# A change to a kernel

A Trainium2 kernel in Tile for eight cores. Each change is traced through the code before it is run; then its result is given, and at the end why.

## The inputs

From the reference program:

~~~python
kernel_name = 'mk_conv_attn_hybrid_d2_conv_nchw128_cc7736'
~~~

The reference program's inputs, by name, type and shape, before any split over the cores:

~~~text
x: bfloat16 [32, 128, 32, 32]
L0_conv_weight: bfloat16 [128, 128, 3, 3]
L0_conv_bias: bfloat16 [128]
L1_attn_ln_weight: bfloat16 [128]
L1_attn_ln_bias: bfloat16 [128]
L1_ffn_router_w: bfloat16 [128, 8]
L1_ffn_router_b: bfloat16 [8]
L1_ffn_expert_w: bfloat16 [8, 128, 128]
L1_ffn_expert_b: bfloat16 [8, 128]
~~~

## The kernel

This version passes the check below.

~~~python
import math
from contextlib import nullcontext
from concourse import bass, mybir
from concourse.libnrt import CoreAddress, get_dma_mask_from_physical
from concourse.masks import make_identity
from concourse.replica_groups import logical_to_physical_core_id
ACTF = mybir.ActivationFunctionType
ALU = mybir.AluOpType
AX = mybir.AxisListType
F32 = mybir.dt.float32
BF16 = mybir.dt.bfloat16
LN2 = math.log(2.0)
PSB = {"S": 2, "pa": 2, "c": 1, "m": 1}
def input_shard_spec():
    return {"x": (("core_a", "core_b", "hbm"), None, None, None)}
def kernel(tc, ins, outs):
    nc = tc.nc
    PE, ACT, DVE, POOL, SP = nc.tensor, nc.scalar, nc.vector, nc.gpsimd, nc.sync
    NI = 4
    out = outs[0]
    out_v = out[:, :, :, :].rearrange("(r i) c h w -> i c r (h w)", i=NI)
    def bc(ap, shape):
        return ap.broadcast_to(shape)
    with (
        tc.sbuf_pool(name="const", bufs=1) as cp,
        tc.sbuf_pool(name="big", bufs=2) as bp,
        tc.sbuf_pool(name="mid", bufs=2) as mp,
        tc.sbuf_pool(name="small", bufs=3) as sp,
        tc.tile_pool(name="dram", bufs=4, space=bass.MemoryType.DRAM) as dp,
        tc.psum_pool(name="ps", bufs=1) as pp,
    ):
        ACT.preload_act_table_set("natural_log_exp_and_others")
        xr = cp.tile([128, NI, 1024], BF16, name="xr")
        def load_x(i):
            SP.dma_start(out=xr[:, i, :], in_=ins["x"][i].rearrange("c h w -> c (h w)"))
        load_x(0)
        wf = cp.tile([128, 128, 9], BF16, name="wf")
        ACT.dma_start(out=wf[:], in_=ins["L0_conv_weight"][:, :, :, :].rearrange("f c i j -> f c (i j)"))
        ident = cp.tile([128, 128], BF16, name="ident")
        make_identity(nc, ident[:])
        grp = cp.tile([128, 128], F32, name="grp")
        POOL.memset(grp[:], 0.25)
        g3 = grp[:].rearrange("p (a b) -> p a b", b=4)
        POOL.affine_select(out=g3, in_=g3, compare_op=ALU.is_ge, fill=0.0, base=0, pattern=[[-4, 32], [0, 4]], channel_multiplier=1)
        POOL.affine_select(out=g3, in_=g3, compare_op=ALU.is_ge, fill=0.0, base=3, pattern=[[4, 32], [0, 4]], channel_multiplier=-1)
        cbias = {}
        for v in (1e-5, 18 * LN2, 1e-6):
            t = cp.tile([128, 1], F32, name="c%d" % len(cbias))
            POOL.memset(t[:], float(v))
            cbias[v] = t
        xps = []
        for k in range(2):
            t = cp.tile([128, 3, 34, 32], BF16, name="xp%d" % k)
            DVE.memset(t[:, :, 0, :], 0.0)
            DVE.memset(t[:, :, 33, :], 0.0)
            DVE.memset(t[:, 0, :, 0:1], 0.0)
            DVE.memset(t[:, 2, :, 31:32], 0.0)
            xps.append(t)
        rows = {}
        for nm, key, n in (("cb", "L0_conv_bias", 128), ("lw", "L1_attn_ln_weight", 128), ("lb", "L1_attn_ln_bias", 128), ("rb", "L1_ffn_router_b", 8)):
            t = cp.tile([128, n], BF16, name=nm)
            ACT.dma_start(out=t[:], in_=ins[key][:].unsqueeze(0).broadcast_to([128, n]))
            rows[nm] = t
        for i in range(1, NI):
            load_x(i)
        we = cp.tile([128, 8, 128], BF16, name="we")
        ACT.dma_start(out=we[:], in_=ins["L1_ffn_expert_w"][:, :, :].rearrange("e d c -> d e c"))
        rw = cp.tile([128, 8], BF16, name="rw")
        ACT.dma_start(out=rw[:], in_=ins["L1_ffn_router_w"][:, :])
        evs = []
        for k in range(2):
            t = cp.tile([128, 7, 1024], BF16, name="ev%d" % k)
            (DVE if k else POOL).memset(t[:], 0.0)
            evs.append(t)
        gcount = [0]
        st = [dict(parts=[]) for _ in range(NI)]
        def group_norm(imgs):
            n = len(imgs)
            gs = sp.tile([128, n, 2, 6], F32, name="gs%d" % n, bufs=1)
            mv = sp.tile([128, n, 2], F32, name="mv%d" % n, bufs=1)
            for k, i in enumerate(imgs):
                for h in range(2):
                    DVE.bn_stats(out=gs[:, k, h, :], in_=xr[:, i, 512 * h : 512 * h + 512])
                DVE.bn_aggr(out=mv[:, k, :], in_=gs[:, k].rearrange("p a b -> p (a b)"))
            sq = sp.tile([128, n], F32, name="sq%d" % n, bufs=1)
            DVE.tensor_tensor(out=sq[:], in0=mv[:, :, 0], in1=mv[:, :, 0], op=ALU.mult)
            DVE.tensor_tensor(out=mv[:, :, 1], in0=mv[:, :, 1], in1=sq[:], op=ALU.add)
            pg = pp.tile([128, n, 2], F32, name="pg", tag="m", bufs=1)
            PE.matmul(pg[:].rearrange("p a b -> p (a b)"), grp[:], mv[:].rearrange("p a b -> p (a b)"))
            gm = sp.tile([128, n, 2], F32, name="gm%d" % n, bufs=1)
            DVE.tensor_copy(out=gm[:], in_=pg[:])
            gv = sp.tile([128, n], F32, name="gv%d" % n, bufs=1)
            DVE.tensor_tensor(out=gv[:], in0=gm[:, :, 0], in1=gm[:, :, 0], op=ALU.mult)
            DVE.tensor_tensor(out=gv[:], in0=gm[:, :, 1], in1=gv[:], op=ALU.subtract)
            gl = sp.tile([128, n], F32, name="gl%d" % n, bufs=1)
            ACT.activation(gl[:], gv[:], ACTF.Ln, bias=cbias[1e-5][:])
            gr = sp.tile([128, n], F32, name="gr%d" % n, bufs=1)
            ACT.activation(gr[:], gl[:], ACTF.Exp, scale=-0.5)
            gb = sp.tile([128, n], F32, name="gb%d" % n, bufs=1)
            DVE.scalar_tensor_tensor(out=gb[:], in0=gm[:, :, 0], scalar=-1.0, in1=gr[:], op0=ALU.mult, op1=ALU.mult)
            for k, i in enumerate(imgs):
                st[i].update(gsc=gr[:, k : k + 1], gbi=gb[:, k : k + 1])
        def ln_stats(src, n, pre):
            bs = sp.tile([128, n, 6], F32, name=pre + "bs")
            mv = sp.tile([128, n, 2], F32, name=pre + "mv")
            for b in range(n):
                DVE.bn_stats(out=bs[:, b, :], in_=src[:, b, :])
                DVE.bn_aggr(out=mv[:, b, :], in_=bs[:, b, :])
            return mv
        def rstd_of(mv, n, eps, pre):
            lv = sp.tile([128, n], F32, name=pre + "lv")
            ACT.activation(lv[:], mv[:, :, 1], ACTF.Ln, bias=cbias[eps][:])
            r = sp.tile([128, n], F32, name=pre + "r")
            ACT.activation(r[:], lv[:], ACTF.Exp, scale=-0.5)
            return r
        def a_conv(i, tag):
            d = st[i]
            xp = xps[i % 2]
            x3 = xr[:, i, :].rearrange("p (h w) -> p h w", w=32)
            for eng, j, o0, i0, n in ((DVE, 1, 0, 0, 32), (POOL, 0, 1, 0, 31), (DVE, 2, 0, 1, 31)):
                last = eng.tensor_scalar(out=xp[:, j, 1:33, o0 : o0 + n], in0=x3[:, :, i0 : i0 + n], scalar1=d["gsc"], scalar2=d["gbi"], op0=ALU.mult, op1=ALU.add)
            t = mp.tile([128, 8, 128], F32, name="t", bufs=3)
            bs = sp.tile([128, 8, 6], F32, name="abs")
            mv = sp.tile([128, 8, 2], F32, name="amv")
            for h in range(2):
                pc = pp.tile([128, 4, 128], F32, name="pc", tag=tag, bufs=PSB[tag])
                for k in range(4):
                    b = 4 * h + k
                    PE.matmul(pc[:, k, :], xr[:, i, 128 * b : 128 * b + 128], ident[:], start=True, stop=False)
                    for tap in (1, 4, 7, 2, 5, 8, 0, 3, 6):
                        ti, tj = divmod(tap, 3)
                        PE.matmul(pc[:, k, :], xp[:, tj, 4 * b + ti : 4 * b + ti + 4, :].rearrange("p a b -> p (a b)"), wt[:, tap, :], start=False, stop=(tap == 6))
                DVE.tensor_tensor(out=t[:, 4 * h : 4 * h + 4, :], in0=pc[:], in1=bc(rows["cb"][:].unsqueeze(1), [128, 4, 128]), op=ALU.add)
                for b in range(4 * h, 4 * h + 4):
                    DVE.bn_stats(out=bs[:, b, :], in_=t[:, b, :])
                    DVE.bn_aggr(out=mv[:, b, :], in_=bs[:, b, :])
            d.update(t=t, mv=mv)
            return last
        def a_chain(i):
            d = st[i]
            t, mv = d["t"], d["mv"]
            lv = sp.tile([128, 2, 8], F32, name="alv")
            DVE.tensor_scalar(out=lv[:, 0, :], in0=mv[:, :, 1], scalar1=1e-5, scalar2=None, op0=ALU.add)
            DVE.scalar_tensor_tensor(out=lv[:, 1, :], in0=lv[:, 0, :], scalar=1e-24 / 128, in1=mv[:, :, 1], op0=ALU.mult, op1=ALU.max)
            lq = sp.tile([128, 2, 8], F32, name="alq")
            ACT.activation(lq[:], lv[:], ACTF.Ln, scale=2.0**36)
            rs = sp.tile([128, 2, 8], F32, name="ars")
            ACT.activation(rs[:], lq[:], ACTF.Exp, scale=-0.5, bias=cbias[18 * LN2][:])
            rstd, xs = rs[:, 0, :], rs[:, 1, :]
            nmu = sp.tile([128, 8], F32, name="nmu")
            DVE.tensor_scalar(out=nmu[:], in0=mv[:, :, 0], scalar1=-1.0, scalar2=None, op0=ALU.mult)
            xb = sp.tile([128, 8], F32, name="xb")
            DVE.tensor_tensor(out=xb[:], in0=nmu[:], in1=xs, op=ALU.mult)
            xn = mp.tile([128, 8, 128], BF16, name="xn", bufs=1)
            z = mp.tile([128, 8, 128], BF16, name="z")
            zab = mp.tile([128, 8, 2, 128], BF16, name="zab")
            for b in range(5, 8):
                ACT.activation(xn[:, b, :], t[:, b, :], ACTF.Identity, scale=xs[:, b : b + 1], bias=xb[:, b : b + 1])
            for b in range(5):
                DVE.tensor_scalar(out=xn[:, b, :], in0=t[:, b, :], scalar1=mv[:, b, 0:1], scalar2=xs[:, b : b + 1], op0=ALU.subtract, op1=ALU.mult)
            pt = pp.tile([128, 8, 128], BF16, name="pt", tag="S", bufs=2)
            for b in range(8):
                PE.transpose(pt[:, b, :], xn[:, b, :], ident[:])
            xnT = mp.tile([128, 1024], BF16, name="xnT")
            ACT.copy(xnT[:], pt[:].rearrange("p a b -> p (a b)"))
            nM = sp.tile([128, 8], F32, name="nM")
            DVE.tensor_tensor(out=nM[:], in0=xs, in1=xs, op=ALU.mult)
            DVE.scalar_tensor_tensor(out=nM[:], in0=nM[:], scalar=-2.0, in1=mv[:, :, 1], op0=ALU.mult, op1=ALU.mult)
            eM = sp.tile([128, 2, 8], F32, name="eM")
            ACT.activation(eM[:, 0, :], nM[:], ACTF.Exp, scale=-1.0)
            ACT.activation(eM[:, 1, :], nM[:], ACTF.Exp, scale=1.0)
            rA = sp.tile([128, 8], F32, name="rA")
            DVE.tensor_tensor(out=rA[:], in0=rstd, in1=eM[:, 0, :], op=ALU.mult)
            for b in range(8):
                POOL.tensor_scalar(out=z[:, b, :], in0=t[:, b, :], scalar1=nmu[:, b : b + 1], scalar2=rstd[:, b : b + 1], op0=ALU.add, op1=ALU.mult)
            for b in range(8):
                POOL.tensor_scalar(out=zab[:, b, 0, :], in0=t[:, b, :], scalar1=nmu[:, b : b + 1], scalar2=rA[:, b : b + 1], op0=ALU.add, op1=ALU.mult)
            POOL.tensor_tensor(out=t[:], in0=t[:], in1=bc(rows["lb"][:].unsqueeze(1), [128, 8, 128]), op=ALU.add)
            d.update(xnT=xnT, nM=nM, eM=eM, z=z, zab=zab, tb=t)
        def stage_b(i):
            d = st[i]
            E = bp.tile([128, 8, 1024], BF16, name="E")
            rsum = sp.tile([128, 8], F32, name="rsum")
            ri = sp.tile([128, 8], F32, name="ri")
            xnT = d["xnT"]
            for m in range(8):
                ps = pp.tile([128, 1024], F32, name="ps", tag="S", bufs=2)
                for h in range(2):
                    PE.matmul(ps[:, 512 * h : 512 * h + 512], xnT[:, 128 * m : 128 * m + 128], xnT[:, 512 * h : 512 * h + 512])
                ACT.activation(E[:, m, :], ps[:], ACTF.Exp, scale=2.0 / 128, bias=d["nM"][:, m : m + 1], accum_out=rsum[:, m : m + 1])
                if m % 2 == 1:
                    DVE.reciprocal(out=ri[:, m - 1 : m + 1], in_=rsum[:, m - 1 : m + 1])
                    for b in (m - 1, m):
                        DVE.tensor_scalar(out=d["zab"][:, b, 1, :], in0=d["z"][:, b, :], scalar1=ri[:, b : b + 1], scalar2=-0.1, op0=ALU.mult, op1=ALU.mult)
            sA = sp.tile([128, 8], F32, name="sA")
            DVE.scalar_tensor_tensor(out=sA[:], in0=ri[:], scalar=-0.1, in1=d["eM"][:, 1, :], op0=ALU.mult, op1=ALU.mult)
            d.update(E=E, sA=sA)
        def c_av(i, b0, n):
            d = st[i]
            E, z, zab, sA = d["E"], d["z"], d["zab"], d["sA"]
            u = mp.tile([128, n, 128], F32, name="u%d" % n, tag="u", bufs=1)
            y = mp.tile([128, n, 128], F32, name="y%d" % n, tag="y", bufs=2)
            bs = sp.tile([128, n, 6], F32, name="cbs%d" % n)
            mv = sp.tile([128, n, 2], F32, name="cmv%d" % n)
            for p in range(n // 2):
                pa = pp.tile([128, 2, 2, 128], F32, name="pa", tag="pa", bufs=2)
                for k in range(2):
                    q = 2 * p + k
                    nb = b0 + q
                    for m in range(8):
                        PE.matmul(pa[:, k].rearrange("p a b -> p (a b)"), E[:, m, 128 * nb : 128 * nb + 128], zab[:, m].rearrange("p a b -> p (a b)"), start=(m == 0), stop=False)
                    PE.matmul(pa[:, k, 1, :], ident[:], z[:, nb, :], start=False, stop=True)
                    ACT.activation(u[:, q, :], pa[:, k, 0, :], ACTF.Copy, scale=sA[:, nb : nb + 1])
                yl = DVE.tensor_tensor(out=y[:, 2 * p : 2 * p + 2, :], in0=pa[:, :, 1, :], in1=u[:, 2 * p : 2 * p + 2, :], op=ALU.add)
                for q in (2 * p, 2 * p + 1):
                    DVE.bn_stats(out=bs[:, q, :], in_=y[:, q, :])
                    DVE.bn_aggr(out=mv[:, q, :], in_=bs[:, q, :])
            d["parts"].append(dict(b0=b0, n=n, y=y, mv=mv))
            return yl
        def c_chain(i, part, dma=True):
            d = st[i]
            pd = d["parts"][part]
            b0, n, y, mv = pd["b0"], pd["n"], pd["y"], pd["mv"]
            r2 = rstd_of(mv, n, 1e-6, "c%d" % n)
            nb2 = sp.tile([128, n], F32, name="nb2%d" % n)
            DVE.scalar_tensor_tensor(out=nb2[:], in0=mv[:, :, 0], scalar=-1.0, in1=r2[:], op0=ALU.mult, op1=ALU.mult)
            o = mp.tile([128, n, 128], BF16, name="o%d" % n, tag="o", bufs=2)
            t2b = mp.tile([128, n, 128], BF16, name="t2b%d" % n, tag="t2b", bufs=1)
            bs = sp.tile([128, n, 6], F32, name="ebs%d" % n)
            mv3 = sp.tile([128, n, 2], F32, name="emv%d" % n)
            w = min(n, 4)
            for h in range(n // w):
                sl = slice(w * h, w * h + w)
                for b in range(w * h, w * h + w):
                    ACT.activation(o[:, b, :], y[:, b, :], ACTF.Identity, scale=r2[:, b : b + 1], bias=nb2[:, b : b + 1])
                DVE.tensor_tensor(out=o[:, sl, :], in0=o[:, sl, :], in1=bc(rows["lw"][:].unsqueeze(1), [128, w, 128]), op=ALU.mult)
                DVE.tensor_tensor(out=t2b[:, sl, :], in0=o[:, sl, :], in1=d["tb"][:, b0 + w * h : b0 + w * h + w, :], op=ALU.add)
                for b in range(w * h, w * h + w):
                    DVE.bn_stats(out=bs[:, b, :], in_=t2b[:, b, :])
                    DVE.bn_aggr(out=mv3[:, b, :], in_=bs[:, b, :])
            r3 = rstd_of(mv3, n, 1e-5, "e%d" % n)
            pt = pp.tile([128, n, 128], BF16, name="pt2", tag="m", bufs=1)
            for b in range(n):
                PE.transpose(pt[:, b, :], t2b[:, b, :], ident[:])
            t2T = mp.tile([128, n, 128], BF16, name="t2T%d" % n, tag="t2T")
            ACT.copy(t2T[:], pt[:])
            pl = pp.tile([128, n, 8], F32, name="pl", tag="m", bufs=1)
            for b in range(n):
                PE.matmul(pl[:, b, :], t2T[:, b, :], rwh[:], start=True, stop=False)
                PE.matmul(pl[:, b, :], t2T[:, b, :], rwl[:], start=False, stop=True)
            S8 = [128, n, 8]
            r3b = bc(r3[:].unsqueeze(2), S8)
            l = sp.tile(S8, F32, name="l%d" % n)
            for b in range(n):
                DVE.scalar_tensor_tensor(out=l[:, b, :], in0=pl[:, b, :], scalar=r3[:, b : b + 1], in1=rbt[:], op0=ALU.mult, op1=ALU.add)
            mx = sp.tile(S8, F32, name="mx%d" % n)
            for b in range(n):
                DVE.max(out=mx[:, b, :], in_=l[:, b, :])
            dl = sp.tile([128, n, 9], F32, name="dl%d" % n)
            DVE.tensor_tensor(out=dl[:, :, 0:8], in0=l[:], in1=bc(mx[:, :, 0:1], S8), op=ALU.subtract)
            DVE.tensor_tensor(out=dl[:, :, 8:9], in0=mx[:, :, 1:2], in1=mx[:, :, 0:1], op=ALU.subtract)
            el = sp.tile([128, n, 9], F32, name="el%d" % n)
            ACT.activation(el[:], dl[:], ACTF.Exp)
            k1 = sp.tile(S8, F32, name="k1%d" % n)
            DVE.tensor_tensor(out=k1[:], in0=l[:], in1=bc(mx[:, :, 1:2], S8), op=ALU.is_ge)
            den = sp.tile([128, n, 1], F32, name="den%d" % n)
            DVE.tensor_scalar(out=den[:], in0=el[:, :, 8:9], scalar1=1.0, scalar2=None, op0=ALU.add)
            DVE.reciprocal(out=den[:], in_=den[:])
            DVE.tensor_tensor(out=k1[:], in0=k1[:], in1=el[:, :, 0:8], op=ALU.mult)
            g = sp.tile([128, 2, 8, 8], BF16, name="g%d" % n, bufs=2)
            if n < 8:
                POOL.memset(g[:], 0.0)
            DVE.tensor_tensor(out=k1[:], in0=k1[:], in1=bc(den[:], S8), op=ALU.mult)
            DVE.tensor_tensor(out=g[:, 0, :n, :], in0=k1[:], in1=r3b, op=ALU.mult)
            DVE.tensor_copy(out=g[:, 1, :n, :], in_=k1[:])
            pgt = pp.tile([128, 128], BF16, name="pgt", tag="m", bufs=1)
            PE.transpose(pgt[:], g[:].rearrange("p a b e -> p (a b e)"), ident[:])
            gT = sp.tile([128, 128], BF16, name="gT")
            gl = DVE.tensor_copy(out=gT[:], in_=pgt[:])
            gbc = bp.tile([128, 8, n, 128], BF16, name="gbc%d" % n, tag="gbc")
            if dma:
                gd = dp.tile([8, n, 128], BF16, name="gd%d" % n)
                SP.dma_start(out=gd[:, :, :].rearrange("e b t -> b e t"), in_=gT[0 : 8 * n, :])
                for h in range(2):
                    gl = SP.dma_start(out=gbc[:, 4 * h : 4 * h + 4].rearrange("p a b t -> p (a b t)"), in_=gd[4 * h : 4 * h + 4, :, :].rearrange("e b t -> (e b t)").unsqueeze(0).broadcast_to([128, 4 * n * 128]))
            pd.update(g=g, gT=gT, gbc=gbc, t2T=t2T, dma=dma)
            return gl
        def gather(ev, ob, N):
            with tc.collective(replica_groups=[list(range(8))], shared_outs=[ev[:]], sems=1, alternate_barrier_sems=True) as cc:
                for arm in tc.SwitchCoreId([mybir.EngineType.Pool], n=256):
                    r = arm.logical % 8
                    base = arm.logical - r
                    phys = [logical_to_physical_core_id(base + k, arm.node_id_4) for k in range(8)]
                    masks = [get_dma_mask_from_physical(phys[k], phys[0]) for k in range(8)]
                    if r == 0:
                        cc.wait_entry_barrier(synchronizes=[ev[:]])
                        cc.wait_inc(cc.sems[0], sum(bin(m).count("1") for m in masks[1:]), acquire=[ev[:]], expected_ns=4000)
                    else:
                        dst = CoreAddress.from_physical(phys[0])
                        cc.remote_dma(ev[:, r - 1, :N], ob[:], remote_sem=cc.sems[0], pid=dst.pnc, routing_id=dst.rid, dma_engine_mask=masks[r])
        def stage_d(i, part, ptag="c", zg_after=None, out_after=None):
            pd = st[i]["parts"][part]
            b0, n, gbc, gT, g = pd["b0"], pd["n"], pd["gbc"], pd["gT"], pd["g"]
            t2T = pd["t2T"][:].rearrange("p a b -> p (a b)")
            N = 128 * n
            gb = gbc[:].rearrange("p e b t -> p e (b t)")
            w = min(N, 512)
            with tc.issue_after(zg_after.ins) if zg_after is not None else nullcontext():
                for e in range(0, 8, 2):
                    if not pd["dma"]:
                        pb = pp.tile([128, 2, N], F32, name="pb", tag="S", bufs=2)
                        for k in range(2):
                            for b in range(n):
                                PE.matmul(pb[:, k, 128 * b : 128 * b + 128], bc(g[:, 0, b, e + k : e + k + 1], [128, 128]), ident[:])
                        DVE.tensor_tensor(out=gb[:, e, :], in0=pb[:, 0, :], in1=t2T, op=ALU.mult)
                        ACT.copy(gb[:, e + 1, :], pb[:, 1, :])
                        DVE.tensor_tensor(out=gb[:, e + 1, :], in0=t2T, in1=gb[:, e + 1, :], op=ALU.mult)
                    elif e == 6:
                        for k in range(2):
                            POOL.tensor_tensor(out=gb[:, e + k, :], in0=t2T, in1=gb[:, e + k, :], op=ALU.mult)
                    else:
                        DVE.tensor_tensor(out=gb[:, e : e + 2, :], in0=bc(t2T.unsqueeze(1), [128, 2, N]), in1=gb[:, e : e + 2, :], op=ALU.mult)
            ob = mp.tile([128, N], BF16, name="ob%d" % n, tag="ob")
            for h in range(N // w):
                pf = pp.tile([128, w], F32, name="pf%d" % w, tag=ptag, bufs=PSB[ptag])
                hs = slice(w * h, w * h + w)
                PE.matmul(pf[:], ident[:], t2T[:, hs], start=True, stop=False, skip_group_check=True)
                for k in range(w // 128):
                    PE.matmul(pf[:, 128 * k : 128 * k + 128], bsel[:, 4 * h + k, :], gT[:], start=False, stop=False, skip_group_check=True)
                for e in range(8):
                    PE.matmul(pf[:], wec[:, e, :], gb[:, e, hs], start=False, stop=(e == 7), skip_group_check=True)
                ACT.copy(ob[:, hs], pf[:])
            cols = slice(128 * b0, 128 * b0 + N)
            ev = evs[gcount[0] % len(evs)]
            gcount[0] += 1
            gather(ev, ob, N)
            with tc.issue_after(out_after.ins) if out_after is not None else nullcontext():
                SP.dma_start(out=out_v[i][:, 0, cols], in_=ob[:])
                SP.dma_start(out=out_v[i][:, 1:8, cols], in_=ev[:, :, :N])
        group_norm([0])
        wt = cp.tile([128, 9, 128], BF16, name="wt")
        for t0 in range(0, 9, 8):
            n = min(8, 9 - t0)
            pw = pp.tile([128, 8, 128], BF16, name="pw", tag="S", bufs=2)
            for k in range(n):
                PE.transpose(pw[:, k, :], wf[:, :, t0 + k], ident[:])
            ACT.copy(wt[:, t0 : t0 + n, :], pw[:, :n, :])
        last = a_conv(0, "pa")
        a_chain(0)
        with tc.issue_after(last.ins):
            group_norm([1, 2, 3])
        stage_b(0)
        a_conv(1, "pa")
        a_chain(1)
        with tc.issue_after(last.ins):
            o128 = cp.tile([128, 128], BF16, name="o128")
            POOL.memset(o128[:], 1.0 / 128)
            wec = cp.tile([128, 8, 128], BF16, name="wec")
            for h in range(2):
                pm = pp.tile([128, 4, 128], F32, name="pm", tag="m", bufs=1)
                PE.matmul(pm[:].rearrange("p a b -> p (a b)"), o128[:], we[:, 4 * h : 4 * h + 4, :].rearrange("p a b -> p (a b)"))
                DVE.tensor_tensor(out=wec[:, 4 * h : 4 * h + 4, :], in0=we[:, 4 * h : 4 * h + 4, :], in1=pm[:], op=ALU.subtract)
            pm = pp.tile([128, 8], F32, name="pm", tag="m", bufs=1)
            PE.matmul(pm[:], o128[:], rw[:])
            rwc = cp.tile([128, 8], F32, name="rwc")
            rwh = cp.tile([128, 8], BF16, name="rwh")
            rwl = cp.tile([128, 8], BF16, name="rwl")
            DVE.tensor_tensor(out=rwc[:], in0=rw[:], in1=pm[:], op=ALU.subtract)
            DVE.tensor_copy(out=rwh[:], in_=rwc[:])
            DVE.tensor_tensor(out=rwl[:], in0=rwc[:], in1=rwh[:], op=ALU.subtract)
            tie = cp.tile([128, 8], F32, name="tie")
            POOL.iota(tie[:], [[1, 8]], base=0, channel_multiplier=0, allow_small_or_imprecise_dtypes=True)
            rbt = cp.tile([128, 8], F32, name="rbt")
            DVE.scalar_tensor_tensor(out=rbt[:], in0=tie[:], scalar=-1e-7, in1=rows["rb"][:], op0=ALU.mult, op1=ALU.add)
            bsel = cp.tile([128, 8, 128], BF16, name="bsel")
            POOL.memset(bsel[:], 0.0)
            for b in range(8):
                SP.dma_start(out=bsel[64 + 8 * b : 72 + 8 * b, b, :], in_=ins["L1_ffn_expert_b"][:, :])
        stage_b(1)
        c_av(0, 0, 8)
        c_chain(0, 0)
        a_conv(2, "c")
        a_chain(2)
        stage_b(2)
        y1 = c_av(1, 0, 8)
        q1 = c_chain(1, 0)
        a_conv(3, "c")
        a_chain(3)
        stage_d(0, 0, zg_after=y1, out_after=q1)
        stage_b(3)
        c_av(2, 0, 8)
        q2 = c_chain(2, 0)
        c_av(3, 0, 4)
        y3 = c_av(3, 4, 4)
        stage_d(1, 0, zg_after=y3, out_after=q2)
        q3 = c_chain(3, 0)
        g3 = c_chain(3, 1, dma=False)
        stage_d(2, 0, zg_after=y3, out_after=q3)
        stage_d(3, 0, "pa", zg_after=g3)
        stage_d(3, 1, "pa")
~~~

## The check

Each version is built for the chip and then run in the instruction-level simulator with its race detector on. The run must end, and the outputs must be finite and agree with the reference within bounds. A version can fail by a data race, a semaphore race, a deadlock, NaN or inf, wrong values, a read of memory that it has not written, or a refusal by the build. The simulator fills memory that was never written with NaN and refuses most reads of bytes that still belong to an earlier tile. Tile gives a tile its slot at its first write; tiles of one tag take their slots in the order in which the code first writes them, while other ready work may be reordered; a deadlock over slots is found when the kernel is built.

## Change 1, to the kernel above

~~~diff
--- before.py
+++ after.py
@@ -10,7 +10,7 @@
 F32 = mybir.dt.float32
 BF16 = mybir.dt.bfloat16
 LN2 = math.log(2.0)
-PSB = {"S": 2, "pa": 2, "c": 1, "m": 1}
+PSB = {"S": 2, "pa": 3, "m": 1}
 def input_shard_spec():
     return {"x": (("core_a", "core_b", "hbm"), None, None, None)}
 def kernel(tc, ins, outs):
@@ -74,29 +74,33 @@
             evs.append(t)
         gcount = [0]
         st = [dict(parts=[]) for _ in range(NI)]
-        def group_norm(imgs):
-            n = len(imgs)
-            gs = sp.tile([128, n, 2, 6], F32, name="gs%d" % n, bufs=1)
-            mv = sp.tile([128, n, 2], F32, name="mv%d" % n, bufs=1)
+        def group_norm(imgs, on_act):
+            n, nm = len(imgs), imgs[0]
+            mv = sp.tile([128, n, 2], F32, name="mv%d" % nm, bufs=1)
             for k, i in enumerate(imgs):
-                for h in range(2):
-                    DVE.bn_stats(out=gs[:, k, h, :], in_=xr[:, i, 512 * h : 512 * h + 512])
-                DVE.bn_aggr(out=mv[:, k, :], in_=gs[:, k].rearrange("p a b -> p (a b)"))
-            sq = sp.tile([128, n], F32, name="sq%d" % n, bufs=1)
-            DVE.tensor_tensor(out=sq[:], in0=mv[:, :, 0], in1=mv[:, :, 0], op=ALU.mult)
-            DVE.tensor_tensor(out=mv[:, :, 1], in0=mv[:, :, 1], in1=sq[:], op=ALU.add)
+                if on_act:
+                    junk = mp.tile([128, 1024], BF16, name="junk", tag="xn", bufs=1)
+                    ACT.activation(junk[:], xr[:, i, :], ACTF.Identity, scale=1.0 / 1024, accum_out=mv[:, k, 0:1])
+                    ACT.activation(junk[:], xr[:, i, :], ACTF.Square, scale=1.0 / 32, accum_out=mv[:, k, 1:2])
+                else:
+                    gs = sp.tile([128, 2, 6], F32, name="gs%d" % nm, bufs=1)
+                    for h in range(2):
+                        DVE.bn_stats(out=gs[:, h, :], in_=xr[:, i, 512 * h : 512 * h + 512])
+                    DVE.bn_aggr(out=mv[:, k, :], in_=gs[:].rearrange("p a b -> p (a b)"))
+                    DVE.scalar_tensor_tensor(out=mv[:, k, 1:2], in0=mv[:, k, 0:1], scalar=mv[:, k, 0:1], in1=mv[:, k, 1:2], op0=ALU.mult, op1=ALU.add)
+            yield
             pg = pp.tile([128, n, 2], F32, name="pg", tag="m", bufs=1)
             PE.matmul(pg[:].rearrange("p a b -> p (a b)"), grp[:], mv[:].rearrange("p a b -> p (a b)"))
-            gm = sp.tile([128, n, 2], F32, name="gm%d" % n, bufs=1)
+            gm = sp.tile([128, n, 2], F32, name="gm%d" % nm, bufs=1)
             DVE.tensor_copy(out=gm[:], in_=pg[:])
-            gv = sp.tile([128, n], F32, name="gv%d" % n, bufs=1)
+            gv = sp.tile([128, n], F32, name="gv%d" % nm, bufs=1)
             DVE.tensor_tensor(out=gv[:], in0=gm[:, :, 0], in1=gm[:, :, 0], op=ALU.mult)
             DVE.tensor_tensor(out=gv[:], in0=gm[:, :, 1], in1=gv[:], op=ALU.subtract)
-            gl = sp.tile([128, n], F32, name="gl%d" % n, bufs=1)
+            gl = sp.tile([128, n], F32, name="gl%d" % nm, bufs=1)
             ACT.activation(gl[:], gv[:], ACTF.Ln, bias=cbias[1e-5][:])
-            gr = sp.tile([128, n], F32, name="gr%d" % n, bufs=1)
+            gr = sp.tile([128, n], F32, name="gr%d" % nm, bufs=1)
             ACT.activation(gr[:], gl[:], ACTF.Exp, scale=-0.5)
-            gb = sp.tile([128, n], F32, name="gb%d" % n, bufs=1)
+            gb = sp.tile([128, n], F32, name="gb%d" % nm, bufs=1)
             DVE.scalar_tensor_tensor(out=gb[:], in0=gm[:, :, 0], scalar=-1.0, in1=gr[:], op0=ALU.mult, op1=ALU.mult)
             for k, i in enumerate(imgs):
                 st[i].update(gsc=gr[:, k : k + 1], gbi=gb[:, k : k + 1])
@@ -113,29 +117,31 @@
             r = sp.tile([128, n], F32, name=pre + "r")
             ACT.activation(r[:], lv[:], ACTF.Exp, scale=-0.5)
             return r
-        def a_conv(i, tag):
+        def a_conv(i):
             d = st[i]
             xp = xps[i % 2]
             x3 = xr[:, i, :].rearrange("p (h w) -> p h w", w=32)
             for eng, j, o0, i0, n in ((DVE, 1, 0, 0, 32), (POOL, 0, 1, 0, 31), (DVE, 2, 0, 1, 31)):
-                last = eng.tensor_scalar(out=xp[:, j, 1:33, o0 : o0 + n], in0=x3[:, :, i0 : i0 + n], scalar1=d["gsc"], scalar2=d["gbi"], op0=ALU.mult, op1=ALU.add)
+                eng.tensor_scalar(out=xp[:, j, 1:33, o0 : o0 + n], in0=x3[:, :, i0 : i0 + n], scalar1=d["gsc"], scalar2=d["gbi"], op0=ALU.mult, op1=ALU.add)
             t = mp.tile([128, 8, 128], F32, name="t", bufs=3)
             bs = sp.tile([128, 8, 6], F32, name="abs")
             mv = sp.tile([128, 8, 2], F32, name="amv")
+            d.update(t=t, mv=mv)
             for h in range(2):
-                pc = pp.tile([128, 4, 128], F32, name="pc", tag=tag, bufs=PSB[tag])
+                pc = pp.tile([128, 4, 128], F32, name="pc", tag="pa", bufs=3)
                 for k in range(4):
                     b = 4 * h + k
                     PE.matmul(pc[:, k, :], xr[:, i, 128 * b : 128 * b + 128], ident[:], start=True, stop=False)
                     for tap in (1, 4, 7, 2, 5, 8, 0, 3, 6):
                         ti, tj = divmod(tap, 3)
-                        PE.matmul(pc[:, k, :], xp[:, tj, 4 * b + ti : 4 * b + ti + 4, :].rearrange("p a b -> p (a b)"), wt[:, tap, :], start=False, stop=(tap == 6))
+                        PE.matmul(pc[:, k, :], xp[:, tj, 4 * b + ti : 4 * b + ti + 4, :].rearrange("p a b -> p (a b)"), w["wt"][:, tap, :], start=False, stop=(tap == 6))
+                    if k < 3:
+                        yield
                 DVE.tensor_tensor(out=t[:, 4 * h : 4 * h + 4, :], in0=pc[:], in1=bc(rows["cb"][:].unsqueeze(1), [128, 4, 128]), op=ALU.add)
                 for b in range(4 * h, 4 * h + 4):
                     DVE.bn_stats(out=bs[:, b, :], in_=t[:, b, :])
                     DVE.bn_aggr(out=mv[:, b, :], in_=bs[:, b, :])
-            d.update(t=t, mv=mv)
-            return last
+                yield
         def a_chain(i):
             d = st[i]
             t, mv = d["t"], d["mv"]
@@ -158,11 +164,6 @@
                 ACT.activation(xn[:, b, :], t[:, b, :], ACTF.Identity, scale=xs[:, b : b + 1], bias=xb[:, b : b + 1])
             for b in range(5):
                 DVE.tensor_scalar(out=xn[:, b, :], in0=t[:, b, :], scalar1=mv[:, b, 0:1], scalar2=xs[:, b : b + 1], op0=ALU.subtract, op1=ALU.mult)
-            pt = pp.tile([128, 8, 128], BF16, name="pt", tag="S", bufs=2)
-            for b in range(8):
-                PE.transpose(pt[:, b, :], xn[:, b, :], ident[:])
-            xnT = mp.tile([128, 1024], BF16, name="xnT")
-            ACT.copy(xnT[:], pt[:].rearrange("p a b -> p (a b)"))
             nM = sp.tile([128, 8], F32, name="nM")
             DVE.tensor_tensor(out=nM[:], in0=xs, in1=xs, op=ALU.mult)
             DVE.scalar_tensor_tensor(out=nM[:], in0=nM[:], scalar=-2.0, in1=mv[:, :, 1], op0=ALU.mult, op1=ALU.mult)
@@ -176,6 +177,12 @@
             for b in range(8):
                 POOL.tensor_scalar(out=zab[:, b, 0, :], in0=t[:, b, :], scalar1=nmu[:, b : b + 1], scalar2=rA[:, b : b + 1], op0=ALU.add, op1=ALU.mult)
             POOL.tensor_tensor(out=t[:], in0=t[:], in1=bc(rows["lb"][:].unsqueeze(1), [128, 8, 128]), op=ALU.add)
+            yield
+            pt = pp.tile([128, 8, 128], BF16, name="pt", tag="S", bufs=2)
+            for b in range(8):
+                PE.transpose(pt[:, b, :], xn[:, b, :], ident[:])
+            xnT = mp.tile([128, 1024], BF16, name="xnT")
+            ACT.copy(xnT[:], pt[:].rearrange("p a b -> p (a b)"))
             d.update(xnT=xnT, nM=nM, eM=eM, z=z, zab=zab, tb=t)
         def stage_b(i):
             d = st[i]
@@ -192,6 +199,8 @@
                     DVE.reciprocal(out=ri[:, m - 1 : m + 1], in_=rsum[:, m - 1 : m + 1])
                     for b in (m - 1, m):
                         DVE.tensor_scalar(out=d["zab"][:, b, 1, :], in0=d["z"][:, b, :], scalar1=ri[:, b : b + 1], scalar2=-0.1, op0=ALU.mult, op1=ALU.mult)
+                if m < 7:
+                    yield
             sA = sp.tile([128, 8], F32, name="sA")
             DVE.scalar_tensor_tensor(out=sA[:], in0=ri[:], scalar=-0.1, in1=d["eM"][:, 1, :], op0=ALU.mult, op1=ALU.mult)
             d.update(E=E, sA=sA)
@@ -203,7 +212,7 @@
             bs = sp.tile([128, n, 6], F32, name="cbs%d" % n)
             mv = sp.tile([128, n, 2], F32, name="cmv%d" % n)
             for p in range(n // 2):
-                pa = pp.tile([128, 2, 2, 128], F32, name="pa", tag="pa", bufs=2)
+                pa = pp.tile([128, 2, 2, 128], F32, name="pa", tag="pa", bufs=3)
                 for k in range(2):
                     q = 2 * p + k
                     nb = b0 + q
@@ -211,12 +220,16 @@
                         PE.matmul(pa[:, k].rearrange("p a b -> p (a b)"), E[:, m, 128 * nb : 128 * nb + 128], zab[:, m].rearrange("p a b -> p (a b)"), start=(m == 0), stop=False)
                     PE.matmul(pa[:, k, 1, :], ident[:], z[:, nb, :], start=False, stop=True)
                     ACT.activation(u[:, q, :], pa[:, k, 0, :], ACTF.Copy, scale=sA[:, nb : nb + 1])
+                    if k == 0:
+                        yield
                 yl = DVE.tensor_tensor(out=y[:, 2 * p : 2 * p + 2, :], in0=pa[:, :, 1, :], in1=u[:, 2 * p : 2 * p + 2, :], op=ALU.add)
                 for q in (2 * p, 2 * p + 1):
                     DVE.bn_stats(out=bs[:, q, :], in_=y[:, q, :])
                     DVE.bn_aggr(out=mv[:, q, :], in_=bs[:, q, :])
+                if p < n // 2 - 1:
+                    yield
             d["parts"].append(dict(b0=b0, n=n, y=y, mv=mv))
-            return yl
+            d["yl"] = yl
         def c_chain(i, part, dma=True):
             d = st[i]
             pd = d["parts"][part]
@@ -228,31 +241,33 @@
             t2b = mp.tile([128, n, 128], BF16, name="t2b%d" % n, tag="t2b", bufs=1)
             bs = sp.tile([128, n, 6], F32, name="ebs%d" % n)
             mv3 = sp.tile([128, n, 2], F32, name="emv%d" % n)
-            w = min(n, 4)
-            for h in range(n // w):
-                sl = slice(w * h, w * h + w)
-                for b in range(w * h, w * h + w):
+            nw = min(n, 4)
+            for h in range(n // nw):
+                sl = slice(nw * h, nw * h + nw)
+                for b in range(nw * h, nw * h + nw):
                     ACT.activation(o[:, b, :], y[:, b, :], ACTF.Identity, scale=r2[:, b : b + 1], bias=nb2[:, b : b + 1])
-                DVE.tensor_tensor(out=o[:, sl, :], in0=o[:, sl, :], in1=bc(rows["lw"][:].unsqueeze(1), [128, w, 128]), op=ALU.mult)
-                DVE.tensor_tensor(out=t2b[:, sl, :], in0=o[:, sl, :], in1=d["tb"][:, b0 + w * h : b0 + w * h + w, :], op=ALU.add)
-                for b in range(w * h, w * h + w):
+                DVE.tensor_tensor(out=o[:, sl, :], in0=o[:, sl, :], in1=bc(rows["lw"][:].unsqueeze(1), [128, nw, 128]), op=ALU.mult)
+                DVE.tensor_tensor(out=t2b[:, sl, :], in0=o[:, sl, :], in1=d["tb"][:, b0 + nw * h : b0 + nw * h + nw, :], op=ALU.add)
+                for b in range(nw * h, nw * h + nw):
                     DVE.bn_stats(out=bs[:, b, :], in_=t2b[:, b, :])
                     DVE.bn_aggr(out=mv3[:, b, :], in_=bs[:, b, :])
             r3 = rstd_of(mv3, n, 1e-5, "e%d" % n)
+            yield
             pt = pp.tile([128, n, 128], BF16, name="pt2", tag="m", bufs=1)
             for b in range(n):
                 PE.transpose(pt[:, b, :], t2b[:, b, :], ident[:])
-            t2T = mp.tile([128, n, 128], BF16, name="t2T%d" % n, tag="t2T")
+            t2T = mp.tile([128, n, 128], BF16, name="t2T%d" % n, tag="t2T", bufs=4)
             ACT.copy(t2T[:], pt[:])
+            yield
             pl = pp.tile([128, n, 8], F32, name="pl", tag="m", bufs=1)
             for b in range(n):
-                PE.matmul(pl[:, b, :], t2T[:, b, :], rwh[:], start=True, stop=False)
-                PE.matmul(pl[:, b, :], t2T[:, b, :], rwl[:], start=False, stop=True)
+                PE.matmul(pl[:, b, :], t2T[:, b, :], w["rwh"][:], start=True, stop=False)
+                PE.matmul(pl[:, b, :], t2T[:, b, :], w["rwl"][:], start=False, stop=True)
             S8 = [128, n, 8]
             r3b = bc(r3[:].unsqueeze(2), S8)
             l = sp.tile(S8, F32, name="l%d" % n)
             for b in range(n):
-                DVE.scalar_tensor_tensor(out=l[:, b, :], in0=pl[:, b, :], scalar=r3[:, b : b + 1], in1=rbt[:], op0=ALU.mult, op1=ALU.add)
+                DVE.scalar_tensor_tensor(out=l[:, b, :], in0=pl[:, b, :], scalar=r3[:, b : b + 1], in1=w["rbt"][:], op0=ALU.mult, op1=ALU.add)
             mx = sp.tile(S8, F32, name="mx%d" % n)
             for b in range(n):
                 DVE.max(out=mx[:, b, :], in_=l[:, b, :])
@@ -273,6 +288,8 @@
             DVE.tensor_tensor(out=k1[:], in0=k1[:], in1=bc(den[:], S8), op=ALU.mult)
             DVE.tensor_tensor(out=g[:, 0, :n, :], in0=k1[:], in1=r3b, op=ALU.mult)
             DVE.tensor_copy(out=g[:, 1, :n, :], in_=k1[:])
+            pd.update(g=g, t2T=t2T, dma=dma)
+            yield
             pgt = pp.tile([128, 128], BF16, name="pgt", tag="m", bufs=1)
             PE.transpose(pgt[:], g[:].rearrange("p a b e -> p (a b e)"), ident[:])
             gT = sp.tile([128, 128], BF16, name="gT")
@@ -283,8 +300,7 @@
                 SP.dma_start(out=gd[:, :, :].rearrange("e b t -> b e t"), in_=gT[0 : 8 * n, :])
                 for h in range(2):
                     gl = SP.dma_start(out=gbc[:, 4 * h : 4 * h + 4].rearrange("p a b t -> p (a b t)"), in_=gd[4 * h : 4 * h + 4, :, :].rearrange("e b t -> (e b t)").unsqueeze(0).broadcast_to([128, 4 * n * 128]))
-            pd.update(g=g, gT=gT, gbc=gbc, t2T=t2T, dma=dma)
-            return gl
+            pd.update(gT=gT, gbc=gbc, gl=gl)
         def gather(ev, ob, N):
             with tc.collective(replica_groups=[list(range(8))], shared_outs=[ev[:]], sems=1, alternate_barrier_sems=True) as cc:
                 for arm in tc.SwitchCoreId([mybir.EngineType.Pool], n=256):
@@ -298,13 +314,13 @@
                     else:
                         dst = CoreAddress.from_physical(phys[0])
                         cc.remote_dma(ev[:, r - 1, :N], ob[:], remote_sem=cc.sems[0], pid=dst.pnc, routing_id=dst.rid, dma_engine_mask=masks[r])
-        def stage_d(i, part, ptag="c", zg_after=None, out_after=None):
+        def stage_d(i, part, zg_after=None, out_after=None, pool=True):
             pd = st[i]["parts"][part]
             b0, n, gbc, gT, g = pd["b0"], pd["n"], pd["gbc"], pd["gT"], pd["g"]
             t2T = pd["t2T"][:].rearrange("p a b -> p (a b)")
             N = 128 * n
             gb = gbc[:].rearrange("p e b t -> p e (b t)")
-            w = min(N, 512)
+            W = min(N, 512)
             with tc.issue_after(zg_after.ins) if zg_after is not None else nullcontext():
                 for e in range(0, 8, 2):
                     if not pd["dma"]:
@@ -315,21 +331,27 @@
                         DVE.tensor_tensor(out=gb[:, e, :], in0=pb[:, 0, :], in1=t2T, op=ALU.mult)
                         ACT.copy(gb[:, e + 1, :], pb[:, 1, :])
                         DVE.tensor_tensor(out=gb[:, e + 1, :], in0=t2T, in1=gb[:, e + 1, :], op=ALU.mult)
-                    elif e == 6:
+                    elif e == 6 and pool:
                         for k in range(2):
                             POOL.tensor_tensor(out=gb[:, e + k, :], in0=t2T, in1=gb[:, e + k, :], op=ALU.mult)
                     else:
                         DVE.tensor_tensor(out=gb[:, e : e + 2, :], in0=bc(t2T.unsqueeze(1), [128, 2, N]), in1=gb[:, e : e + 2, :], op=ALU.mult)
+                    if not pd["dma"] and e < 6:
+                        yield
             ob = mp.tile([128, N], BF16, name="ob%d" % n, tag="ob")
-            for h in range(N // w):
-                pf = pp.tile([128, w], F32, name="pf%d" % w, tag=ptag, bufs=PSB[ptag])
-                hs = slice(w * h, w * h + w)
+            if pd["dma"]:
+                yield
+            for h in range(N // W):
+                pf = pp.tile([128, W], F32, name="pf%d" % W, tag="pa", bufs=3)
+                hs = slice(W * h, W * h + W)
                 PE.matmul(pf[:], ident[:], t2T[:, hs], start=True, stop=False, skip_group_check=True)
-                for k in range(w // 128):
-                    PE.matmul(pf[:, 128 * k : 128 * k + 128], bsel[:, 4 * h + k, :], gT[:], start=False, stop=False, skip_group_check=True)
+                for k in range(W // 128):
+                    PE.matmul(pf[:, 128 * k : 128 * k + 128], w["bsel"][:, 4 * h + k, :], gT[:], start=False, stop=False, skip_group_check=True)
                 for e in range(8):
-                    PE.matmul(pf[:], wec[:, e, :], gb[:, e, hs], start=False, stop=(e == 7), skip_group_check=True)
+                    PE.matmul(pf[:], w["wec"][:, e, :], gb[:, e, hs], start=False, stop=(e == 7), skip_group_check=True)
                 ACT.copy(ob[:, hs], pf[:])
+                if h < N // W - 1:
+                    yield
             cols = slice(128 * b0, 128 * b0 + N)
             ev = evs[gcount[0] % len(evs)]
             gcount[0] += 1
@@ -337,22 +359,16 @@
             with tc.issue_after(out_after.ins) if out_after is not None else nullcontext():
                 SP.dma_start(out=out_v[i][:, 0, cols], in_=ob[:])
                 SP.dma_start(out=out_v[i][:, 1:8, cols], in_=ev[:, :, :N])
-        group_norm([0])
-        wt = cp.tile([128, 9, 128], BF16, name="wt")
-        for t0 in range(0, 9, 8):
-            n = min(8, 9 - t0)
-            pw = pp.tile([128, 8, 128], BF16, name="pw", tag="S", bufs=2)
-            for k in range(n):
-                PE.transpose(pw[:, k, :], wf[:, :, t0 + k], ident[:])
-            ACT.copy(wt[:, t0 : t0 + n, :], pw[:, :n, :])
-        last = a_conv(0, "pa")
-        a_chain(0)
-        with tc.issue_after(last.ins):
-            group_norm([1, 2, 3])
-        stage_b(0)
-        a_conv(1, "pa")
-        a_chain(1)
-        with tc.issue_after(last.ins):
+        def conv_weights():
+            wt = cp.tile([128, 9, 128], BF16, name="wt")
+            for t0 in range(0, 9, 8):
+                n = min(8, 9 - t0)
+                pw = pp.tile([128, 8, 128], BF16, name="pw", tag="S", bufs=2)
+                for k in range(n):
+                    PE.transpose(pw[:, k, :], wf[:, :, t0 + k], ident[:])
+                ACT.copy(wt[:, t0 : t0 + n, :], pw[:, :n, :])
+            w["wt"] = wt
+        def other_weights():
             o128 = cp.tile([128, 128], BF16, name="o128")
             POOL.memset(o128[:], 1.0 / 128)
             wec = cp.tile([128, 8, 128], BF16, name="wec")
@@ -376,25 +392,109 @@
             POOL.memset(bsel[:], 0.0)
             for b in range(8):
                 SP.dma_start(out=bsel[64 + 8 * b : 72 + 8 * b, b, :], in_=ins["L1_ffn_expert_b"][:, :])
-        stage_b(1)
-        c_av(0, 0, 8)
-        c_chain(0, 0)
-        a_conv(2, "c")
-        a_chain(2)
-        stage_b(2)
-        y1 = c_av(1, 0, 8)
-        q1 = c_chain(1, 0)
-        a_conv(3, "c")
-        a_chain(3)
-        stage_d(0, 0, zg_after=y1, out_after=q1)
-        stage_b(3)
-        c_av(2, 0, 8)
-        q2 = c_chain(2, 0)
-        c_av(3, 0, 4)
-        y3 = c_av(3, 4, 4)
-        stage_d(1, 0, zg_after=y3, out_after=q2)
-        q3 = c_chain(3, 0)
-        g3 = c_chain(3, 1, dma=False)
-        stage_d(2, 0, zg_after=y3, out_after=q3)
-        stage_d(3, 0, "pa", zg_after=g3)
-        stage_d(3, 1, "pa")
+            w.update(rwh=rwh, rwl=rwl, rbt=rbt, wec=wec, bsel=bsel)
+        def steps(gen, n=100):
+            for _ in range(n):
+                try:
+                    next(gen)
+                except StopIteration:
+                    return
+        def mix(*gens):
+            gens = list(gens)
+            while gens:
+                for g in list(gens):
+                    try:
+                        next(g)
+                    except StopIteration:
+                        gens.remove(g)
+        w = {}
+        with tc.manual_schedule(engines={mybir.EngineType.PE}):
+            gn0, gn1, gn2 = group_norm([0], False), group_norm([1], True), group_norm([2, 3], True)
+            steps(gn0)
+            conv_weights()
+            cv = [a_conv(i) for i in range(NI)]
+            ac = [a_chain(i) for i in range(NI)]
+            sb = [stage_b(i) for i in range(NI)]
+            av = [c_av(i, 0, 8) for i in range(3)] + [c_av(3, 0, 4), c_av(3, 4, 4)]
+            cc_ = [c_chain(i, 0) for i in range(3)] + [c_chain(3, 0, dma=False), c_chain(3, 1, dma=False)]
+            steps(cv[0], 6)
+            steps(gn1, 1)
+            steps(cv[0])
+            steps(gn1)
+            steps(ac[0], 1)
+            steps(gn2, 1)
+            steps(ac[0])
+            steps(sb[0], 2)
+            steps(cv[1], 1)
+            mix(sb[0], cv[1])
+            steps(cv[1])
+            steps(ac[1], 1)
+            steps(gn2)
+            other_weights()
+            steps(av[0], 2)
+            steps(ac[1])
+            mix(sb[1], av[0])
+            steps(av[0])
+            steps(cc_[0], 1)
+            steps(cv[2])
+            steps(ac[2], 1)
+            steps(cc_[0], 1)
+            steps(av[1], 1)
+            steps(cc_[0], 1)
+            steps(av[1], 1)
+            steps(ac[2])
+            for k in range(3):
+                steps(sb[2], 1)
+                steps(av[1], 1)
+            steps(cc_[0])
+            for k in range(3):
+                steps(sb[2], 1)
+                steps(av[1], 1)
+            steps(av[1])
+            steps(cc_[1], 1)
+            steps(sb[2], 1)
+            steps(cv[3], 2)
+            steps(sb[2])
+            steps(cv[3])
+            steps(ac[3], 1)
+            steps(cc_[1], 1)
+            d0 = stage_d(0, 0, zg_after=st[1]["yl"], out_after=None)
+            steps(d0, 2)
+            steps(cc_[1], 1)
+            steps(d0)
+            steps(av[2], 2)
+            steps(ac[3])
+            for k in range(3):
+                steps(sb[3], 1)
+                steps(av[2], 1)
+            steps(cc_[1])
+            for k in range(3):
+                steps(sb[3], 1)
+                steps(av[2], 1)
+            steps(av[2])
+            steps(cc_[2], 1)
+            steps(sb[3])
+            steps(av[3])
+            steps(cc_[2], 1)
+            steps(cc_[3], 1)
+            steps(av[4], 2)
+            steps(cc_[2], 1)
+            steps(av[4])
+            steps(cc_[4], 1)
+            d1 = stage_d(1, 0, zg_after=st[3]["yl"])
+            steps(cc_[3], 1)
+            steps(d1, 1)
+            steps(cc_[2])
+            steps(d1, 1)
+            steps(cc_[3], 1)
+            steps(cc_[4], 1)
+            steps(d1)
+            steps(cc_[4], 1)
+            steps(cc_[3])
+            d3a = stage_d(3, 0)
+            steps(d3a)
+            steps(cc_[4])
+            d2 = stage_d(2, 0, zg_after=st[3]["parts"][1]["gl"], pool=False)
+            steps(d2)
+            d3b = stage_d(3, 1)
+            steps(d3b)
~~~

### Trace

1. The diff, in order.
   - `PSB` drops `"c"` and raises `"pa"` to 3.
   - `group_norm` becomes a generator. Images 1, 2 and 3 take their moments from ACT with `accum_out`, through `junk` on tag `xn`.
   - `a_conv`, `a_chain`, `stage_b`, `c_av`, `c_chain` and `stage_d` gain `yield`s. `pc` and `pf` move to tag `pa`, `t2T` gets `bufs=4`, and `pool=` is added.
   - Weight code moves into functions that fill the dict `w`; the local `w` becomes `nw` or `W`.
   - A driver runs the generators under `tc.manual_schedule(engines={PE})`. The order is now d0, d1, d3a, d2, d3b, and part (3,0) also uses `dma=False`.

2. PSUM space. `S` holds 2 tiles of [128,1024] F32, which is 4 banks. `pa` holds 3 tiles of 2 KiB and `m` holds 1. The sum is 8 banks, exactly what the Trainium skill's PSUM page gives. `pb` [128,2,512] F32 is two banks and fits an `S` slot.

3. SBUF space. Growth is two `t2T` slots, 4096 bytes.
   - const is about 62,800 bytes (`ev` 28,672, `xp` 13,056, `xr` 8,192 among them).
   - big is 65,536 and mid is 61,440 (`t` 12,288, `zab`, `y` and `t2T` 8,192 each).
   - small is about 14,300.
   - The total is near 204,000 against about 212,900 usable, so roughly 8.7 KiB stays free.

4. New moments. Identity with `scale=1.0 / 1024` sums to the mean. Square with `scale=1.0 / 32` gives x²/1024 and sums to E[x²]. The DVE branch computes mean·mean + var, again E[x²]. Later code subtracts gm0² as before. Does `accum_out` need zeroing? `rsum` in `stage_b` takes it unseeded and with an F32 target in the passing code, and the Trainium skill's table page says fp32 results are added along the free dim. `mv` is F32. Square and Identity are cheap functions that every table set carries, per the ScalarE page.

5. Names before use. `w = {}` is bound before any generator runs.
   - `w["wt"]` is filled by `conv_weights()` before `cv[0]`; the rest comes from `other_weights()`, before `cc_[0]`'s third step.
   - `gsc`: `gn0` is exhausted before `cv[0]`, `gn1` before `cv[1]`, `gn2` before `cv[2]`.
   - `E` and `sA`: `sb[i]` ends before `av[i]` first steps, for i = 0 to 3.
   - `st[3]["parts"][1]` exists after `steps(av[4])`, and its `"gl"` after `steps(cc_[4])`, before d2.
   - `st[1]["yl"]` and `st[3]["yl"]` are set before d0 and d1 are created. No name is read early.

6. Tag `xn`, one slot. First writes run junk(1), xn0, junk(2), junk(3), xn1. junk(2) is written in `steps(gn2, 1)`, yet xn0's last readers are the transposes in the later `steps(ac[0])`. Is that a cycle? PE order there is cv[0], gn1's `pg`, then those transposes. They need only xn0 and an `S` slot, whose `pw` was read by the `wt` copy. ACT is not in manual order, so the `xnT` copy can precede junk(2). gn2's `pg` comes later on PE, after junk(3). There is no cycle.

7. Tag `t2b`, one slot. cc_[4] step 1 writes t2b(3b) before the code issues cc_[3] step 2, which transposes t2b(3a). The transposes depend on t2b(3a) and on the `m` slot left by cc_[2]'s `pl`, already read by DVE into `l`. DVE can be scheduled with 3b after them, and the 3b transposes on PE come later still. This resolves.

8. Other slots under fixed PE order.
   - `t2T`: the fifth tile (3b) needs t2T0, released by d0, which ended long before.
   - `gT` with 3 slots: 3a needs gT0 (d0 done), 3b needs gT1 (`steps(d1)` precedes both finals).
   - `gbc` with 2 slots: first writes are 0, 1, 2, then 3a inside d3a, then 3b inside d3b. 2 waits for d0, 3a for d1, 3b for d3a. Each of those matmul runs sits earlier on PE.
   - `g4` has two slots for two tiles.
   - `E`: E2 needs av[0], E3 needs av[1]; both finished.
   - `z`/`zab`: z2 needs av[0], z3 needs av[1]; both finished.
   - `t`: t3 needs t0, read last in cc_[0] step 1.
   - `u`: each `av` ends before the next begins. `y`: y3a needs cc_[1] step 1, y3b needs cc_[2] step 1, both earlier.

9. `m`, one slot: each of `pg`, `pm`, `pt2`, `pl` and `pgt` is written and read inside a single step, so the interleaving of cc_[2], cc_[3] and cc_[4] never leaves one open. `pa`: do the yields split an accumulation group? In `a_conv` the yield follows tap 6 (`stop`), in `c_av` it follows the `z` matmul, and in `stage_d` it follows the whole `pf`. A later `start=True` in the same bank clears bits only of finished groups, and between yields PE writes other banks.

10. Mixed runs. `mix(sb[0], cv[1])` alternates `ps` and `pc`. `ps` is freed by the Exp, which needs an `E` slot and `nM`, both free of later PE work. `mix(sb[1], av[0])` frees `pa` through ACT into `u` and DVE into `y`; neither waits on a later PE instruction.

11. Gathers. `gcount` gives d0 ev0, d1 ev1, d3a ev0, d2 ev1, d3b ev0. All cores trace the same order. Dropping `out_after` can put an output store ahead of the `gd` DMAs on SP, but the gather it waits for needs nothing from those. With d2's `pool=False` all of its products go to DVE, legal SBUF operands. No `yield` lies inside an active `issue_after`: the yields inside that block occur only for `dma=False`, where `zg_after` is None.

12. Weighing. The risk sits in fixed PE order meeting slots whose release is issued later in the code, chiefly `junk` on tag `xn` and t2b(3b). The first closes because xn0's transposes need nothing from `junk`, the second because the 3a transposes need nothing from 3b. How `manual_schedule` treats the switch blocks is not printed. The forecast is a pass.

Verdict before the run: it passes the check (chance of passing: 77 in 100).

### Result

The version passed the check.

## Why change 1 passed

A near version deadlocked:

~~~text
concourse.bass_interp.DeadlockException: Deadlock detected!
Tile t2T4_2270 (needed by I-2271, InstTensorCopy from kernel.py::260) is waiting for a slot of tag 't2T' of pool 'mid' (bufs=2); all of that tag's slots are held by t2T8_1434, t2T8_2101.
Tile pgt_2278 (needed by I-2279, InstMatmult from kernel.py::294) is waiting for a slot of tag 'm' of pool 'ps' (bufs=1); all of that tag's slots are held by pt2_2265.
If the tiles on a line above must be live at the same time, raise bufs= for their tag or give some of them another tag.
Core 0, ins I-2281, InstTensorCopy from kernel.py::296 deadlocked waiting for instruction I-2279, InstMatmult from kernel.py::294 to complete in instruction I-2281
[cut]
~~~

From that version to this one:

~~~diff
--- before.py
+++ after.py
@@ -257,5 +257,5 @@
             for b in range(n):
                 PE.transpose(pt[:, b, :], t2b[:, b, :], ident[:])
-            t2T = mp.tile([128, n, 128], BF16, name="t2T%d" % n, tag="t2T")
+            t2T = mp.tile([128, n, 128], BF16, name="t2T%d" % n, tag="t2T", bufs=4)
             ACT.copy(t2T[:], pt[:])
             yield
~~~

The tightest place is the fixed PE order around `steps(cc_[3], 1)`. That step writes `pt2` and copies it to image 3's first `t2T`. It comes before `steps(cc_[2])` (the `pgt` transpose) and before every `pf` matmul of `d1`, the last readers of image 1's `t2T`.

With two slots, images 1 and 2 hold both: the message names t2T8_1434 and t2T8_2101. I-2271, the copy into t2T4_2270, therefore needs `d1` to finish. Until it runs, pt2_2265 keeps the only `m` slot, so pgt_2278 and I-2279 cannot start. `d1`'s matmuls follow that transpose on PE, so the ring closes. That last link comes from the driver's order; the printed part of the message does not show it.

`tag="t2T", bufs=4` cuts the ring. Images 0, 1, 2 and 3a each take a slot, and 3b reuses image 0's, whose readers in `d0` are far earlier on PE. In the kernel before the change two slots sufficed. `stage_d(1, 0, ...)` was written before `c_chain(3, 0)`. `c_chain(3, 1)` was written before `stage_d(2, 0, ...)`, the last reader of image 2's tile, but PE's order was not fixed there, so those ready matmuls could go first.

The deciding rule, in the message and the check's statement on slots: a tile gets its slot at first write and waits until a holder is released. The simulator pass shows nothing about a chip.

The trace in hindsight. The forecast was right. Step 8 came nearest: by its "the fifth tile (3b) needs t2T0, released by d0" the fourth tile, 3a, takes a free slot, and that is what decided it.

Step 9 is false where it says the interleaving "never leaves one open" because each `m` tile is written and read in a single step: the near version has that same interleaving, and pt2_2265 stayed open because its reader waited for a `t2T` slot. With `bufs=4` that reader has a free slot and the claim holds.

Step 4 is false in "per the ScalarE page" for Square: that list on the ScalarE page names relu, copy, identity and abs.

Step 12 ranked `xn` and `t2b` as chief and missed the `t2T`–`m` ring. The pass settles its doubt about the switch blocks for the simulator.

To carry over. When a change fixes one engine's order and moves a producer ahead of an older tile's last reader, count the live tiles of every tag its evacuating copy writes, since a blocked copy also keeps its PSUM slot and stalls that engine if its next instruction needs a slot of that tag and no other is free.
